# A change to a kernel

A Trainium2 kernel in raw Bass. Each change is traced through the code before it is run; then its result is given, and at the end why.

## The inputs

The reference program's inputs, by name, type and shape:

~~~text
x: float32 [8, 2048, 64]
adj: int32 [2048, 2048]
L0_gnn_W_w: float32 [64, 64]
L0_gnn_W_b: float32 [64]
L0_gnn_a: float32 [128, 2048]
L1_gnn_Wh: float32 [4, 64, 64]
L1_gnn_bh: float32 [4, 64]
L1_gnn_Wo: float32 [64, 256]
L1_gnn_bo: float32 [64]
L1_gnn_gamma: float32 [64]
L1_gnn_beta: float32 [64]
~~~

## The kernel

This version passes the check below. Parts that the changes do not touch are left out, as marked.

~~~python
from contextlib import ExitStack, contextmanager
import concourse.bass as bass
from concourse import mybir
ALU = mybir.AluOpType
ACT = mybir.ActivationFunctionType
AX = mybir.AxisListType
F32 = mybir.dt.float32
F16 = mybir.dt.float16
BF16 = mybir.dt.bfloat16
I32 = mybir.dt.int32
U32 = mybir.dt.uint32
P = 128
B, N, D = 8, 2048, 64
H = 4
NT = N // P
BD = B * D
BANK = 512
SCALE = 32768.0
MASKED_SCORE = 1e16
EPS = 1e-5
LAYER1 = B * H
INSTANCES = LAYER1 + B
OPERAND_DMAS = 6
G = 4
UNITS = B * NT // G
FINISH_STEPS = 42
FLUSH = 5
LOG_SCALE = 10.397207708399179
OWN = 3 * BANK
HALF = NT // 2 * D
def build(nc, x, adj, w0, b0, a, wh, bh, wo, bo, gamma, beta, out):
    ctx = ExitStack()
    with ctx:
        def sb(name, shape, dt):
            return ctx.enter_context(nc.sbuf_tensor(name, shape, dt))
        def dram(name, shape, dt):
            return nc.dram_tensor(name, shape, dt, kind="Internal").ap()
        made = {}
        def sem(name):
            if name not in made:
                made[name] = ctx.enter_context(nc.semaphore(name))
            return made[name]
        hT_d = dram("hT_d", [INSTANCES * P, N], F16)
        h_d = dram("h_d", [P, INSTANCES, NT * P], F16)
        z_d = dram("z_d", [P, LAYER1, NT * P], F16)
        mask = sb("mask", [P, NT * N], BF16)
        xs = sb("xs", [P, B * NT * D], F32)
        x_btc = xs[:, :].rearrange("p (b t c) -> p b t c", b=B, t=NT)
        ident = sb("ident", [P, P], F32)
        ident16 = sb("ident16", [P, P], BF16)
        ident_h = sb("ident_h", [P, P], F16)
# ... lines 52 to 64 left out
        scores = sb("scores", [P, 2, N], F32)
        probs = sb("probs", [P, 2, N], F32)
        probsT = sb("probsT", [P, 2, 2, 4, BANK], F16)
        probsT_hi, probsT_lo = probsT[:, 0], probsT[:, 1]
        mask_slot = sb("mask_slot", [P, 2, N], BF16)
        outs = sb("outs", [P, 2, NT * D], F32)
        scratch = sb("scratch", [P, NT * D], F32)
        z_parts = scratch[:, :].bitcast(F16)
        neg_max0 = sb("neg_max0", [P, 2], F32)
        neg_max = sb("neg_max", [P, 2], F32)
        row_sum = sb("row_sum", [P, 2, NT], F32)
        row_inv = sb("row_inv", [P, 2, NT], F32)
# ... lines 77 to 89 left out
        high = probs[:, :, :].rearrange("p u n -> p (u n)").bitcast(BF16).rearrange("p (u n w) -> p u n w", u=2, w=2)[:, :, :, 1]
        highT = probsT[:, 0].rearrange("p u k n -> p u (k n)").bitcast(BF16)
        lowT = probsT[:, 1].rearrange("p u k n -> p u (k n)")
        low = mask_slot[:, :, :].bitcast(F16)
        shifted_max = sb("shifted_max", [P, 2], F32)
        ps = ctx.enter_context(nc.psum_tensor("ps", [P, 8, BANK], F32))
        block = ctx.enter_context(nc.Block())
        def pair(ap):
            return ap.rearrange("p (b c) -> p b c", c=D)
        def attention(first, last, eng, step, peeled=2):
            def apart(instance, parity, tiles, fresh):
                for t in tiles:
                    def tile(lag, t=t):
                        if t >= lag:
                            return parity, t - lag
                        return None if fresh else (1 - parity, NT + t - lag)
                    step((instance - LAYER1) * NT + t, t % 2, instance, t, parity, tile)
            def head(instance, parity, fresh=False):
                apart(instance, parity, range(2), fresh)
            def body(instance, parity, fresh=False):
                apart(instance, parity, range(2, peeled), fresh)
                with strided(eng, peeled, NT, 2) as t:
                    for u in range(2):
                        step((instance - LAYER1) * NT + t + u, u, instance, t + u, parity, lambda lag: (parity, t + u - lag))
            head(first, 0, True)
            body(first, 0, True)
            head(first + 1, 1)
            with strided(eng, first, last - 2, 2) as i:
                for k in range(2):
                    body(i + k + 1, 1 - k)
                    head(i + k + 2, k)
            body(last - 1, 1)
            for t in range(NT, NT + 3):
                step((last - 1 - LAYER1) * NT + t, t % 2, last - 1, None, 1, lambda lag: (1, t - lag) if t - lag < NT else None)
        def unrolled(eng, step):
            def run(i, p, fresh=False):
                for t in range(NT):
                    def back(lag, t=t):
                        if t >= lag:
                            return i, p, t - lag
                        return None if fresh else (i - 1, 1 - p, NT + t - lag)
                    step(i * NT + t, i, t, p, back)
            run(0, 0, True)
            with eng.Fori(0, LAYER1 // 2 - 1) as r:
                run(r * 2 + 1, 1)
                run(r * 2 + 2, 0)
            run(LAYER1 - 1, 1)
            for t in range(NT, NT + FLUSH):
                step((LAYER1 - 1) * NT + t, LAYER1, t, 0, lambda lag: (LAYER1 - 1, 1, t - lag) if t - lag < NT else None)
        @contextmanager
        def strided(eng, first, end, by):
            with eng.Fori(first // by, end // by) as i:
                yield i * by
        def col(ap, i, w=1):
            return ap[:, i * w:(i + 1) * w] if isinstance(i, int) else ap[:, bass.ts(i, w)]
        def gate(eng, name):
            eng.sem_inc(sem(f"{name}_gate"), 1)
        def since(eng, s, n):
            if not (isinstance(n, int) and n <= 0):
                eng.wait_ge(s, n)
        def stage16(buffer, u, at, n):
            return buffer[:, u, at // 2:(at + n) // 2].bitcast(F16)
        def x_parts(u):
            return stage16(scores, u, 0, G * P).rearrange("p (s k c) -> p s k c", s=G, k=2)
        def xT_parts(u):
            return stage16(scores, u, G * P, G * P)
        def z_in(u):
            return stage16(scores, u, 0, H * G * P)
        def zT_parts(u):
            return stage16(scores, u, H * G * P // 2 * 2, H * G * P)
        def h_parts(u):
            return stage16(probs, u, 0, H * G * P)
        def hT_parts(u):
            return stage16(probs, u, H * G * P, H * G * P)
        def banks16(bank, n):
            return ps[:, bank:bank + n, :].rearrange("p a n -> p (a n)").bitcast(F16)
        def outs_free(eng, instance):
            since(eng, sem("outs_taken"), instance - 1)
        def units(eng, step):
            step(0, 0)
            step(1, 1)
            with strided(eng, 2, UNITS - 2, 2) as k:
                for u in range(2):
                    step(k + u, u)
            step(UNITS - 2, 0)
            step(UNITS - 1, 1)
        def within(k):
            return not isinstance(k, int) or 0 <= k < UNITS
        ones16 = k_both[:, 1, 0:P]
        TURN_BANK = (4, 5, 6, 5)
        def high_bank(half):
            return ps[:, 4 + half, :].bitcast(BF16)
        def turns(g, u):
            return (g - u) * 8 + 16
        def out_slot(tt):
            return ps[:, 6 + tt // 4 % 2, tt % 4 * D:(tt % 4 + 1) * D]
        def value_sum(u):
            return scores[:, u, N // 2:N]
        def value_parts(u):
            return outs[:, u, :].bitcast(F16)
        def products(u):
            return ps[:, 2 + 2 * u:4 + 2 * u, :].rearrange("p a n -> p (a n)").rearrange("p (s h d) -> p s h d", s=G, h=H)
        def by_tiles(parts, part):
            return parts.rearrange("p (h s k d) -> p s h k d", h=H, s=G, k=2)[:, :, :, part, :]
        def tile_part(u, part):
            return h_parts(u)[:, 0:G * P].rearrange("p (s k d) -> p s k d", s=G, k=2)[:, :, part, :]
        def stores(k, u):
            return (k - u) * 8
        def half_x1(c):
            return col(xs, c, HALF)
        def half_out(b, half):
            return out[b].rearrange("(p t) c -> p (t c)", t=NT)[:, half * HALF:(half + 1) * HALF]
# ... lines 202 to 208 left out
            def grid(ap):
                return ap.rearrange("p (t c) -> p t c", c=D)
            def over_features(ap):
                return ap.rearrange("p (t o) -> p t o", o=1).to_broadcast([P, NT // 2, D])
            def row(k):
                return rows[:, k:k + 1, :].to_broadcast([P, NT // 2, D])
# ... lines 215 to 220 left out
            def signal(what, instruction, n):
                instruction.then_inc(sem(f"{name}_{what}"), 1)
                eng.wait_ge(sem(f"{name}_{what}"), n)
                gate(eng, name)
# ... lines 225 to 256 left out
                eng.sem_inc(sem("outs_taken"), 1)
# ... lines 258 to 261 left out
        def _(sp):
# ... lines 263 to 274 left out
            def load_adj(t, u):
                sp.dma_start(adj_slot[:, u, :],
                             adj.rearrange("(p t) m -> p (t m)", t=NT)[:, bass.ts(t, N)]).then_inc(sem(f"adj_loaded{u}"), 16)
# ... lines 278 to 303 left out
            def load_part(i, parity, k):
                s = sem(f"operands{parity}")
                if k == 5:
                    sp.dma_start(v_parts[:, parity, :], h_d[:, i, :] if isinstance(i, int) else h_d[:, bass.ds(i, 1), :]).then_inc(s, 16)
                    return
                to, half, part, rows_ = ((q_head, 0, 0, D), (q_tail, 0, 1, D), (k_both, 0, 0, P), (q_head, 1, 0, D), (q_tail, 1, 1, D))[k]
                at = i * P + part * D
                sp.dma_start(to[half * D:half * D + rows_, parity, :],
                             hT_d[at:at + rows_, :] if isinstance(i, int) else hT_d[bass.ds(at, rows_), :]).then_inc(s, 16)
            for i in range(2):
                for k in range(OPERAND_DMAS):
                    load_part(i, i, k)
            def step(g, u, instance, t, parity, tile):
                if t is None:
                    return
                if not (isinstance(g, int) and g == 0):
                    sp.wait_ge(sem("l2_masked1"), g)
                    gate(sp, "sp")
                sp.dma_start(mask_slot[:, 1 - u, :], col(mask, (t + 1) % NT, N)).then_inc(sem(f"mask_staged{1 - u}"), 16)
                k = t - 2 if isinstance(t, int) else OPERAND_DMAS
                if 0 <= k < OPERAND_DMAS and more(instance):
                    if k == 0:
                        sp.wait_ge(sem("l2_weighed"), (instance - LAYER1) * NT)
                        gate(sp, "sp")
                    load_part(instance + 1, 1 - parity, k)
            def more(instance):
                return not isinstance(instance, int) or instance not in (0, LAYER1 - 1, LAYER1, INSTANCES - 1)
            def store_z(i):
                sp.wait_ge(sem("outs_taken"), i + 1)
                gate(sp, "sp")
                sp.dma_start(z_d[:, i, :] if isinstance(i, int) else z_d[:, bass.ds(i, 1), :], z_parts).then_inc(sem("z_stored"), 16)
            def layer1_step(g, i, t, p, back):
                if t == 3 and not isinstance(i, int):
                    sp.wait_ge(sem("weighed"), i * NT)
                    gate(sp, "sp")
                    for k in range(OPERAND_DMAS):
                        load_part(i + 1, 1 - p, k)
                if t == 5 and not (isinstance(i, int) and i == 0):
                    store_z(i - 1)
                if back(2):
                    sp.wait_ge(sem("low_head"), g - 1)
                    gate(sp, "sp")
                    sp.wait_ge(sem("low_rest"), g - 1)
                    gate(sp, "sp")
                    since(sp, sem("weighed"), g - 3)
                    gate(sp, "sp")
                    sp.dma_start_transpose(lowT[:, t % 2, :].rearrange("p (c q) -> p c q", q=P), low[:, t % 2, :]).then_inc(sem(f"low_turned{t % 2}"), 16)
            unrolled(sp, layer1_step)
            store_z(LAYER1 - 1)
            sp.wait_ge(sem("z_stored"), 16 * LAYER1)
            def load_z(b, j):
                sp.dma_start(z_in(j % 2).rearrange("p (h n) -> p h n", h=H),
                             z_d[:, b * H:(b + 1) * H, j * G * P:(j + 1) * G * P] if isinstance(b, int) else
                             z_d[:, bass.ts(b, H), j * G * P:(j + 1) * G * P]).then_inc(sem(f"z_in{j % 2}"), 16)
            load_z(0, 0)
            load_z(0, 1)
            def serve_units(b, last):
                for j in range(NT // G):
                    u = j % 2
                    k = b * (NT // G) + j
                    if not (last and j >= 2):
                        sp.wait_ge(sem("p2_zT"), k + 1)
                        load_z(b + j // 2, (j + 2) % (NT // G))
                    sp.wait_ge(sem("p2_lo"), k + 1)
                    sp.dma_start(h_d[:, LAYER1 + b, j * G * P:(j + 1) * G * P] if isinstance(b, int) else
                                 h_d[:, bass.ds(b + LAYER1, 1), j * G * P:(j + 1) * G * P],
                                 h_parts(u)[:, 0:G * P]).then_inc(sem(f"h2_stored{u}"), 16)
                    sp.wait_ge(sem("p2_hT"), k + 1)
                    sp.dma_start(hT_d[(LAYER1 + b) * P:(LAYER1 + b + 1) * P, j * G * P:(j + 1) * G * P] if isinstance(b, int) else
                                 hT_d[bass.ts(b + LAYER1, P), j * G * P:(j + 1) * G * P],
                                 hT_parts(u)[:, 0:G * P]).then_inc(sem(f"h2T_stored{u}"), 16)
# ... lines 375 to 390 left out
        def _(pool):
# ... lines 392 to 416 left out
            def part_step(k, u):
# ... lines 418 to 422 left out
                gate(pool, "pool")
                pool.tensor_tensor(x_parts(u)[:, :, 1, :], x1, x_parts(u)[:, :, 0, :], ALU.subtract).then_inc(sem("x1_lo"), 1)
            def value_step(k, u):
                pool.wait_ge(sem("p1_value"), k + 1)
                gate(pool, "pool")
                since(pool, sem(f"h_stored{u}"), stores(k, u))
                gate(pool, "pool")
                v = value_sum(u).rearrange("p (s h d) -> p s h d", s=G, h=H)
                pool.tensor_copy(by_tiles(value_parts(u), 0), v).then_inc(sem("p1_value_hi"), 1)
                pool.wait_ge(sem("p1_value_hi"), k + 1)
                gate(pool, "pool")
                pool.tensor_tensor(by_tiles(value_parts(u), 1), v, by_tiles(value_parts(u), 0), ALU.subtract).then_inc(sem("p1_value_lo"), 1)
            def p1_step(k, u):
                part_step(k, u)
                if within(k - 2):
                    value_step(k - 2, u)
            units(pool, p1_step)
            value_step(UNITS - 2, 0)
            value_step(UNITS - 1, 1)
            def split_z(i, p, k):
                n = i * 4 + k + 1
                z = outs[:, p, k * 4 * D:(k + 1) * 4 * D].rearrange("p (t d) -> p t d", t=4)
                parts = z_parts.rearrange("p (t k d) -> p t k d", t=NT, k=2)[:, k * 4:(k + 1) * 4]
                inverses = row_inv[:, p, k * 4:(k + 1) * 4].rearrange("p (t o) -> p t o", o=1).to_broadcast([P, 4, D])
                pool.wait_ge(sem("z_leaky"), n)
                gate(pool, "pool")
                pool.wait_ge(sem("inverse"), n)
                gate(pool, "pool")
                pool.tensor_tensor(z, z, inverses, ALU.mult).then_inc(sem("z_scaled"), 1)
                pool.wait_ge(sem("z_scaled"), n)
                gate(pool, "pool")
                if k == 0:
                    since(pool, sem("z_stored"), i * 16)
                    gate(pool, "pool")
                pool.tensor_copy(parts[:, :, 0, :], z).then_inc(sem("z_hi"), 1)
                pool.wait_ge(sem("z_hi"), n)
                gate(pool, "pool")
                pool.tensor_tensor(parts[:, :, 1, :], z, parts[:, :, 0, :], ALU.subtract).then_inc(sem("outs_taken" if k == 3 else "z_lo"), 1)
            def layer1_step(g, i, t, p, back):
                u = 1 - t % 2
                if back(1):
                    pool.wait_ge(sem("exp_done"), g)
                    gate(pool, "pool")
                    if back(3):
                        pool.wait_ge(sem(f"low_turned{u}"), turns(g - 3, u))
                        gate(pool, "pool")
                    pool.tensor_tensor(low[:, u, N - OWN:N], probs[:, u, N - OWN:N], high[:, u, N - OWN:N], ALU.subtract).then_inc(sem("low_rest"), 1)
                if back(5) and back(5)[2] % 4 == 3:
                    split_z(back(5)[0], back(5)[1], back(5)[2] // 4)
            unrolled(pool, layer1_step)
            def half_batch(b, u, half):
                c = 2 * b + half
                pool.wait_ge(sem("l2_out_copied"), b * NT + (half + 1) * (NT // 2))
                pool.wait_ge(sem("l2_inverse"), b * NT + (half + 1) * (NT // 2))
                gate(pool, "pool")
                finish(pool, c, u, half, "f")
                pool.dma_start(half_out(b, half), half_x1(c)).then_inc(sem("out_stored"), 16)
            pool.wait_ge(sem("z_stored"), 16 * LAYER1)
            with strided(pool, 0, B - 2, 2) as b:
                for u in range(2):
                    for half in range(2):
# ... lines 484 to 492 left out
        def _(pe):
# ... lines 494 to 575 left out
            def step(g, u, instance, t, parity, tile):
                def half(c):
                    since(pe, sem(f"l2_masked{c}"), g)
                    for q in range(2):
                        o = ps[:, 2 * c + q, :]
                        w = slice((2 * c + q) * BANK, (2 * c + q + 1) * BANK)
                        k = col(k_both[:, parity], t, P)
                        pe.matmul(o, k, q_head[:, parity, w], start=True, stop=False)
                        last = pe.matmul(o, k, q_tail[:, parity, w], start=False, stop=True)
                    last.then_inc(sem(f"l2_scores{c}"), 1)
                new, old = tile(1), tile(2)
                def turn(q, slot):
                    for j in range(4):
                        c = 4 * q + j
                        last = pe.matmul(ps[:, TURN_BANK[q], j * P:(j + 1) * P], probs[:, slot, c * P:(c + 1) * P], ident[:, :],
                                         start=(j == 0), stop=(j == 3), is_transpose=True, skip_group_check=True)
                    last.then_inc(sem(f"l2_turned{q}"), 1)
                def weigh(q, lag):
                    pe.wait_ge(sem(f"l2_part_lo{q}"), g - lag + 1)
                    slot, held = (u - lag) % 2, tile(lag)[0]
                    for j in range(4):
                        c = 4 * q + j
                        w, v, v_tail = slice(j * P, (j + 1) * P), slice(c * P, c * P + D), slice(c * P + D, (c + 1) * P)
                        hi, lo = probsT_hi[:, slot, q, w], probsT_lo[:, slot, q, w]
                        pe.matmul(ps[:, 7, 0:D], hi, v_parts[:, held, v], start=(c == 0), stop=False)
                        pe.matmul(ps[:, 7, 0:D], hi, v_parts[:, held, v_tail], start=False, stop=False)
                        last = pe.matmul(ps[:, 7, 0:D], lo, v_parts[:, held, v], start=False, stop=(c == NT - 1))
                    return last
                if t is not None:
                    if isinstance(t, int) and t == 0:
                        pe.wait_ge(sem(f"operands{parity}"), (instance - parity) * (8 * OPERAND_DMAS) + 16 * OPERAND_DMAS)
                    half(0)
                if old:
                    pe.wait_ge(sem("l2_part_lo1"), g - 1)
                    turn(3, u)
                if t is not None:
                    half(1)
                if new:
                    pe.wait_ge(sem("l2_exp_done"), g)
                    since(pe, sem("l2_part_lo0"), g - 1)
                    turn(0, 1 - u)
                if tile(3):
                    weigh(2, 3)
                    weigh(3, 3).then_inc(sem("l2_weighed"), 1)
                if new:
                    since(pe, sem("l2_part_lo3"), g - 1)
                    turn(1, 1 - u)
                    since(pe, sem("l2_part_lo2"), g - 1)
                    turn(2, 1 - u)
                if old:
                    since(pe, sem("l2_out_copied"), g - 2)
                    weigh(0, 2)
                    weigh(1, 2)
            def layer1_step(g, i, t, p, back):
                u = t % 2
                live = t < NT
                turning = back(2)
                if live and t == 0:
                    pe.wait_ge(sem(f"operands{p}"), (i - p) * (8 * OPERAND_DMAS) + 16 * OPERAND_DMAS)
                if back(4):
                    old, held, tt = back(4)
                    pe.wait_ge(sem(f"low_turned{u}"), turns(g - 4, u))
                    for c in range(NT):
                        added = pe.matmul(out_slot(tt), lowT[:, u, c * P:(c + 1) * P], v_parts[:, held, c * P:c * P + D],
                                          start=False, stop=(c == NT - 1))
                    added.then_inc(sem("weighed"), 1)
                if live:
                    since(pe, sem("masked0"), g)
                    since(pe, sem("masked1"), g)
                    for b in range(4):
                        rows_ = slice(b % 2 * D, (b % 2 + 1) * D)
                        pe.matmul(ps[:, b, :], q_head[rows_, p, t * P:(t + 1) * P], q_tail[rows_, p, b * BANK:(b + 1) * BANK], start=True, stop=False)
                for half in range(2):
                    if live:
                        for b in (2 * half, 2 * half + 1):
                            scored = pe.matmul(ps[:, b, :], k_both[:, p, t * P:(t + 1) * P], q_head[:, p, b * BANK:(b + 1) * BANK],
                                               start=False, stop=True)
                        scored.then_inc(sem(f"scores{half}"), 1)
                    if turning:
                        if half == 0:
                            pe.wait_ge(sem("exp_done"), g - 1)
                        since(pe, sem(f"high_copied{half}"), g - 2)
                        for j in range(8):
                            key = (8 * half + j) * P
                            flipped = pe.transpose(high_bank(half)[:, j * P:(j + 1) * P], high[:, u, key:key + P], ident16[:, :])
                        flipped.then_inc(sem(f"turned{half}"), 1)
                if back(3):
                    old, held, tt = back(3)
                    if tt % 4 == 0:
                        since(pe, sem("out_copied"), old * 4 + tt // 4 - 1)
                    for c in range(NT):
                        if c % 8 == 0:
                            pe.wait_ge(sem(f"high_copied{c // 8}"), g - 2)
                        w = highT[:, 1 - u, c * P:(c + 1) * P]
                        pe.matmul(out_slot(tt), w, v_parts[:, held, c * P:c * P + D], start=(c == 0), stop=False)
                        added = pe.matmul(out_slot(tt), w, v_parts[:, held, c * P + D:(c + 1) * P], start=False, stop=False)
                    added.then_inc(sem("high_weighed"), 1)
            unrolled(pe, layer1_step)
            def turn_z(k, u):
                pe.wait_ge(sem(f"z_in{u}"), (k - u) * 8 + 16)
                since(pe, sem("p2_zT_a"), k - 1)
                since(pe, sem("p2_zT_b"), k - 1)
                for c in range(H * G):
                    last = pe.transpose(banks16(2 * u, 2)[:, c * P:(c + 1) * P], z_in(u)[:, c * P:(c + 1) * P], ident_h[:, :])
                last.then_inc(sem("p2_zT"), 1)
            def turn_h2(k, u):
                pe.wait_ge(sem("p2_lo"), k + 1)
                since(pe, sem("p2_hT"), k - 1)
                for s in range(G):
                    last = pe.transpose(banks16(6 + u, 1)[:, s * P:(s + 1) * P], h_parts(u)[:, s * P:(s + 1) * P], ident_h[:, :])
                last.then_inc(sem("p2_turned"), 1)
            def p2_step(k, u):
                pe.wait_ge(sem("p2_zT_a"), k + 1)
                pe.wait_ge(sem("p2_zT_b"), k + 1)
                since(pe, sem("p2_lo"), k - 1)
                for s in range(G):
                    for h in range(H):
                        for part in range(2):
                            last = pe.matmul(ps[:, 4 + u, s * D:(s + 1) * D], zT_parts(u)[:, (h * G + s) * P:(h * G + s + 1) * P],
                                             w16[:, 1, part, h * D:(h + 1) * D],
                                             start=(h == 0 and part == 0), stop=(h == H - 1 and part == 1))
                last.then_inc(sem("p2_h"), 1)
                if within(k + 1):
                    turn_z(k + 1, 1 - u)
                if within(k - 1):
                    turn_h2(k - 1, 1 - u)
# ... lines 702 to 706 left out
        def _(act):
# ... lines 708 to 744 left out
            def step(g, u, instance, t, parity, tile):
                if isinstance(t, int) and t == 2:
                    outs_free(act, instance)
                if tile(1):
                    old, tt = tile(1)
                    act.wait_ge(sem("l2_masked1"), g)
                    since(act, sem("l2_turned3"), g - 2)
                    act.activation(probs[:, 1 - u, :], scores[:, 1 - u, :], ACT.Exp, bias=neg_max[:, 1 - u:2 - u], scale=-1.0,
                                   accum_out=col(row_sum[:, old], tt)).then_inc(sem("l2_exp_done"), 1)
                def head(q, slot, n):
                    act.wait_ge(sem(f"l2_turned{q}"), n)
                    act.activation(probsT_hi[:, slot, q, :], ps[:, TURN_BANK[q], :], ACT.Copy, scale=SCALE).then_inc(sem(f"l2_part_hi{q}"), 1)
                if tile(2):
                    head(3, u, g - 1)
                if tile(1):
                    head(0, 1 - u, g)
                if tile(3):
                    old, tt = tile(3)
                    act.wait_ge(sem("l2_weighed"), g - 2)
                    act.activation(col(outs[:, old], tt, D), ps[:, 7, 0:D], ACT.Copy, scale=1.0 / SCALE).then_inc(sem("l2_out_copied"), 1)
                if tile(1):
                    head(1, 1 - u, g)
                    head(2, 1 - u, g)
            def layer1_step(g, i, t, p, back):
                u = t % 2
                if back(1):
                    old, held, tt = back(1)
                    act.wait_ge(sem("max_shifted"), g)
                    since(act, sem("turned1"), g - 2)
                    since(act, sem("low_rest"), g - 2)
                    since(act, sem("low_head"), g - 2)
                    act.activation(probs[:, 1 - u, :], scores[:, 1 - u, :], ACT.Exp, bias=shifted_max[:, 1 - u:2 - u], scale=-1.0,
                                   accum_out=row_sum[:, held, tt:tt + 1]).then_inc(sem("exp_done"), 1)
                if back(4) and back(4)[2] % 4 == 3:
                    old, held, tt = back(4)
                    k = tt // 4
                    act.wait_ge(sem("weighed"), g - 3)
                    act.copy(outs[:, held, k * 4 * D:(k + 1) * 4 * D], ps[:, 6 + k % 2, 0:4 * D]).then_inc(sem("out_copied"), 1)
                if back(2):
                    since(act, sem("high_weighed"), g - 3)
                    act.wait_ge(sem("turned1"), g - 1)
                    act.copy(highT[:, u, N // 2:N], high_bank(1)).then_inc(sem("high_copied1"), 1)
            unrolled(act, layer1_step)
            def copy_zT(k, u):
                act.wait_ge(sem("p2_zT"), k + 1)
                since(act, sem("p2_h"), k - 1)
                act.copy(zT_parts(u)[:, 0:2 * G * P], banks16(2 * u, 1)).then_inc(sem("p2_zT_a"), 1)
            def p2_step(k, u):
                act.wait_ge(sem("p2_h"), k + 1)
                since(act, sem("p2_turned"), k - 1)
                since(act, sem(f"h2_stored{u}"), stores(k, u))
                act.copy(tile_part(u, 0), ps[:, 4 + u, 0:G * D].rearrange("p (s d) -> p s d", s=G)).then_inc(sem("p2_hi"), 1)
                if within(k + 1):
                    copy_zT(k + 1, 1 - u)
                if within(k - 1):
                    copy_h2T(k - 1, 1 - u)
            def copy_h2T(k, u):
                act.wait_ge(sem("p2_turned"), k + 1)
                since(act, sem(f"h2T_stored{u}"), stores(k, u))
                act.copy(hT_parts(u)[:, 0:G * P], banks16(6 + u, 1)[:, 0:G * P]).then_inc(sem("p2_hT"), 1)
            copy_zT(0, 0)
            units(act, p2_step)
            copy_h2T(UNITS - 1, 1)
            attention(LAYER1, INSTANCES, act, step, 4)
        @block.vector
        def _(dve):
# ... lines 811 to 845 left out
            def over(ap):
                return ap.rearrange("p (b o) -> p b o", o=1).to_broadcast([P, B, D])
# ... lines 848 to 911 left out
            def step(g, u, instance, t, parity, tile):
                def masked(c):
                    dve.wait_ge(sem(f"l2_scores{c}"), g + 1)
                    if c == 1:
                        dve.wait_ge(sem("l2_masked0"), g + 1)
                    w = slice(c * 2 * BANK, (c + 1) * 2 * BANK)
                    if c == 0:
                        dve.wait_ge(sem(f"mask_staged{u}"), (g - u) * 8 + 16)
                        since(dve, sem("l2_exp_done"), g - 1)
                    gate(dve, "dve")
                    start = 3.0e38 if c == 0 else neg_max0[:, u:u + 1]
                    dve.tensor_tensor_reduce(scores[:, u, w], ps[:, 2 * c:2 * c + 2, :].rearrange("p a n -> p (a n)"), mask_slot[:, u, w],
                                             -1.0, start, ALU.add, ALU.min,
                                             (neg_max0 if c == 0 else neg_max)[:, u:u + 1]).then_inc(sem(f"l2_masked{c}"), 1)
                def remainder(q, slot, n):
                    dve.wait_ge(sem(f"l2_part_hi{q}"), n)
                    dve.scalar_tensor_tensor(probsT_lo[:, slot, q, :], ps[:, TURN_BANK[q], :], SCALE, probsT_hi[:, slot, q, :],
                                             ALU.mult, ALU.subtract).then_inc(sem(f"l2_part_lo{q}"), 1)
                if t is not None:
                    masked(0)
                if tile(2):
                    remainder(3, u, g - 1)
                if t is not None:
                    masked(1)
                if tile(1):
                    for q in range(3):
                        remainder(q, 1 - u, g)
                if isinstance(t, int) and t == 1:
                    outs_free(dve, instance)
                if tile(1):
                    new, tt = tile(1)
                    dve.wait_ge(sem("l2_exp_done"), g)
                    dve.reciprocal(col(row_inv[:, new], tt), col(row_sum[:, new], tt)).then_inc(sem("l2_inverse"), 1)
            def layer1_step(g, i, t, p, back):
                u = t % 2
                if back(2):
                    dve.wait_ge(sem("turned0"), g - 1)
                    since(dve, sem("high_weighed"), g - 3)
                    dve.tensor_copy(highT[:, u, 0:N // 2], high_bank(0)).then_inc(sem("high_copied0"), 1)
                for c in range(2):
                    if t < NT:
                        dve.wait_ge(sem(f"scores{c}"), g + 1)
                        if c == 0:
                            since(dve, sem("exp_done"), g - 1)
                        else:
                            dve.wait_ge(sem("masked0"), g + 1)
                        gate(dve, "dve")
                        w = slice(c * 2 * BANK, (c + 1) * 2 * BANK)
                        start = 3.0e38 if c == 0 else neg_max0[:, u:u + 1]
                        dve.tensor_tensor_reduce(scores[:, u, w], ps[:, 2 * c:2 * c + 2, :].rearrange("p a n -> p (a n)"),
                                                 mask[:, t * N + c * 2 * BANK:t * N + (c + 1) * 2 * BANK], -1.0, start, ALU.add, ALU.min,
                                                 (neg_max0 if c == 0 else neg_max)[:, u:u + 1]).then_inc(sem(f"masked{c}"), 1)
                if back(5) and back(5)[2] % 4 == 3:
                    old, held, tt = back(5)
                    k = tt // 4
                    dve.wait_ge(sem("out_copied"), old * 4 + k + 1)
                    four = outs[:, held, k * 4 * D:(k + 1) * 4 * D]
                    dve.scalar_tensor_tensor(four, four, 0.2, four, ALU.mult, ALU.max).then_inc(sem("z_leaky"), 1)
                if t < NT:
                    dve.wait_ge(sem("masked1"), g + 1)
                    dve.tensor_scalar(shifted_max[:, u:u + 1], neg_max[:, u:u + 1], LOG_SCALE, None, ALU.add).then_inc(sem("max_shifted"), 1)
                if back(1):
                    dve.wait_ge(sem("exp_done"), g)
                    if back(3):
                        dve.wait_ge(sem(f"low_turned{1 - u}"), turns(g - 3, 1 - u))
                    dve.tensor_tensor(low[:, 1 - u, 0:N - OWN], probs[:, 1 - u, 0:N - OWN], high[:, 1 - u, 0:N - OWN],
                                      ALU.subtract).then_inc(sem("low_head"), 1)
                if back(2):
                    old, held, tt = back(2)
                    if tt % 4 == 3:
                        dve.reciprocal(row_inv[:, held, tt - 3:tt + 1], row_sum[:, held, tt - 3:tt + 1]).then_inc(sem("inverse"), 1)
            dve.wait_ge(sem("mask_ready"), NT)
            unrolled(dve, layer1_step)
            def copy_zT(k, u):
                dve.wait_ge(sem("p2_zT"), k + 1)
                since(dve, sem("p2_h"), k - 1)
                dve.tensor_copy(zT_parts(u)[:, 2 * G * P:4 * G * P], banks16(2 * u + 1, 1)).then_inc(sem("p2_zT_b"), 1)
            def p2_step(k, u):
                dve.wait_ge(sem("p2_hi"), k + 1)
                dve.tensor_tensor(tile_part(u, 1), ps[:, 4 + u, 0:G * D].rearrange("p (s d) -> p s d", s=G), tile_part(u, 0),
                                  ALU.subtract).then_inc(sem("p2_lo"), 1)
                if within(k + 1):
                    copy_zT(k + 1, 1 - u)
            copy_zT(0, 0)
            units(dve, p2_step)
            attention(LAYER1, INSTANCES, dve, step)
            dve.wait_ge(sem("l2_out_copied"), B * NT)
# ... lines 999 to 1001 left out
_INS = ['x', 'adj', 'L0_gnn_W_w', 'L0_gnn_W_b', 'L0_gnn_a', 'L1_gnn_Wh', 'L1_gnn_bh', 'L1_gnn_Wo', 'L1_gnn_bo',
        'L1_gnn_gamma', 'L1_gnn_beta']
def kernel(**inputs):
# ... lines 1005 to 1010 left out
    for name in _INS:
        v = _np.ascontiguousarray(inputs[name])
        arrays[f"in_{name}"] = v
        args.append(nc.dram_tensor(f"in_{name}", v.shape, _mybir.dt.from_np(v.dtype), kind="ExternalInput").ap())
    args.append(nc.dram_tensor("out_0", (B, N, D), F32, kind="ExternalOutput").ap())
# ... lines 1016 to 1019 left out
~~~

## The check

Each version is built for the chip and then run in the instruction-level simulator with its race detector on. The run must end, and the outputs must be finite and agree with the reference within bounds. A version can fail by a data race, a semaphore race, a deadlock, NaN or inf, wrong values, a read of memory that it has not written, or a refusal by the build. The simulator fills memory that was never written with NaN and refuses most reads of bytes that still belong to an earlier tile.

## Change 1, to the kernel above

~~~diff
--- before.py
+++ after.py
@@ -26,7 +26,6 @@
 FINISH_STEPS = 42
 FLUSH = 5
 LOG_SCALE = 10.397207708399179
-OWN = 3 * BANK
 HALF = NT // 2 * D
 def build(nc, x, adj, w0, b0, a, wh, bh, wo, bo, gamma, beta, out):
     ctx = ExitStack()
@@ -42,7 +41,7 @@
             return made[name]
         hT_d = dram("hT_d", [INSTANCES * P, N], F16)
         h_d = dram("h_d", [P, INSTANCES, NT * P], F16)
-        z_d = dram("z_d", [P, LAYER1, NT * P], F16)
+        z_d = dram("z_d", [P, LAYER1, NT * D], F32)
         mask = sb("mask", [P, NT * N], BF16)
         xs = sb("xs", [P, B * NT * D], F32)
         x_btc = xs[:, :].rearrange("p (b t c) -> p b t c", b=B, t=NT)
@@ -69,7 +68,6 @@
         mask_slot = sb("mask_slot", [P, 2, N], BF16)
         outs = sb("outs", [P, 2, NT * D], F32)
         scratch = sb("scratch", [P, NT * D], F32)
-        z_parts = scratch[:, :].bitcast(F16)
         neg_max0 = sb("neg_max0", [P, 2], F32)
         neg_max = sb("neg_max", [P, 2], F32)
         row_sum = sb("row_sum", [P, 2, NT], F32)
@@ -130,9 +128,11 @@
                         return None if fresh else (i - 1, 1 - p, NT + t - lag)
                     step(i * NT + t, i, t, p, back)
             run(0, 0, True)
-            with eng.Fori(0, LAYER1 // 2 - 1) as r:
-                run(r * 2 + 1, 1)
-                run(r * 2 + 2, 0)
+            run(1, 1)
+            run(2, 0)
+            with nc.Fori(0, LAYER1 // 2 - 2, engines=(eng.engine,), hint_back_edge=True) as r:
+                run(r * 2 + 3, 1)
+                run(r * 2 + 4, 0)
             run(LAYER1 - 1, 1)
             for t in range(NT, NT + FLUSH):
                 step((LAYER1 - 1) * NT + t, LAYER1, t, 0, lambda lag: (LAYER1 - 1, 1, t - lag) if t - lag < NT else None)
@@ -154,7 +154,13 @@
         def xT_parts(u):
             return stage16(scores, u, G * P, G * P)
         def z_in(u):
+            return outs[:, u, :]
+        def z_split(u, part):
+            return stage16(scores, u, 0, H * G * P).rearrange("p (c k d) -> p c k d", k=2, d=D)[:, :, part, :]
+        def z_parts(u):
             return stage16(scores, u, 0, H * G * P)
+        def z_columns(u):
+            return z_in(u).rearrange("p (c d) -> p c d", d=D)
         def zT_parts(u):
             return stage16(scores, u, H * G * P // 2 * 2, H * G * P)
         def h_parts(u):
@@ -164,7 +170,7 @@
         def banks16(bank, n):
             return ps[:, bank:bank + n, :].rearrange("p a n -> p (a n)").bitcast(F16)
         def outs_free(eng, instance):
-            since(eng, sem("outs_taken"), instance - 1)
+            since(eng, sem("outs_taken"), instance - LAYER1 - 1)
         def units(eng, step):
             step(0, 0)
             step(1, 1)
@@ -328,33 +334,39 @@
                     load_part(instance + 1, 1 - parity, k)
             def more(instance):
                 return not isinstance(instance, int) or instance not in (0, LAYER1 - 1, LAYER1, INSTANCES - 1)
-            def store_z(i):
-                sp.wait_ge(sem("outs_taken"), i + 1)
+            def store_z(i, p):
+                sp.wait_ge(sem("out_copied"), i * 4 + 4)
                 gate(sp, "sp")
-                sp.dma_start(z_d[:, i, :] if isinstance(i, int) else z_d[:, bass.ds(i, 1), :], z_parts).then_inc(sem("z_stored"), 16)
+                sp.dma_start(z_d[:, i, :] if isinstance(i, int) else z_d[:, bass.ds(i, 1), :], outs[:, p, :]).then_inc(sem(f"z_stored{p}"), 16)
             def layer1_step(g, i, t, p, back):
-                if t == 3 and not isinstance(i, int):
-                    sp.wait_ge(sem("weighed"), i * NT)
-                    gate(sp, "sp")
-                    for k in range(OPERAND_DMAS):
-                        load_part(i + 1, 1 - p, k)
-                if t == 5 and not (isinstance(i, int) and i == 0):
-                    store_z(i - 1)
-                if back(2):
-                    sp.wait_ge(sem("low_head"), g - 1)
-                    gate(sp, "sp")
-                    sp.wait_ge(sem("low_rest"), g - 1)
-                    gate(sp, "sp")
-                    since(sp, sem("weighed"), g - 3)
-                    gate(sp, "sp")
-                    sp.dma_start_transpose(lowT[:, t % 2, :].rearrange("p (c q) -> p c q", q=P), low[:, t % 2, :]).then_inc(sem(f"low_turned{t % 2}"), 16)
+                u = t % 2
+                for half in range(2):
+                    if back(2):
+                        sp.wait_ge(sem(f"low{half}"), g - 1)
+                        gate(sp, "sp")
+                        if half == 0:
+                            since(sp, sem("weighed"), g - 3)
+                            gate(sp, "sp")
+                        w = slice(half * N // 2, (half + 1) * N // 2)
+                        sp.dma_start_transpose(lowT[:, u, w].rearrange("p (c q) -> p c q", q=P), low[:, u, w]).then_inc(sem(f"low_turned{half}{u}"), 16)
+                k = t - 3
+                if 0 <= k < OPERAND_DMAS and not (isinstance(i, int) and i in (0, LAYER1 - 1, LAYER1)):
+                    if k == 0:
+                        sp.wait_ge(sem("high_weighed"), i * NT)
+                        gate(sp, "sp")
+                        sp.wait_ge(sem("weighed"), i * NT)
+                        gate(sp, "sp")
+                    load_part(i + 1, 1 - p, k)
+                if t == 10 and not (isinstance(i, int) and i == 0):
+                    store_z(i - 1, 1 - p)
             unrolled(sp, layer1_step)
-            store_z(LAYER1 - 1)
-            sp.wait_ge(sem("z_stored"), 16 * LAYER1)
+            store_z(LAYER1 - 1, 1)
+            for u in range(2):
+                sp.wait_ge(sem(f"z_stored{u}"), 8 * LAYER1)
             def load_z(b, j):
                 sp.dma_start(z_in(j % 2).rearrange("p (h n) -> p h n", h=H),
-                             z_d[:, b * H:(b + 1) * H, j * G * P:(j + 1) * G * P] if isinstance(b, int) else
-                             z_d[:, bass.ts(b, H), j * G * P:(j + 1) * G * P]).then_inc(sem(f"z_in{j % 2}"), 16)
+                             z_d[:, b * H:(b + 1) * H, j * G * D:(j + 1) * G * D] if isinstance(b, int) else
+                             z_d[:, bass.ts(b, H), j * G * D:(j + 1) * G * D]).then_inc(sem(f"z_in{j % 2}"), 16)
             load_z(0, 0)
             load_z(0, 1)
             def serve_units(b, last):
@@ -362,7 +374,7 @@
                     u = j % 2
                     k = b * (NT // G) + j
                     if not (last and j >= 2):
-                        sp.wait_ge(sem("p2_zT"), k + 1)
+                        sp.wait_ge(sem("p2_zlo"), k + 1)
                         load_z(b + j // 2, (j + 2) % (NT // G))
                     sp.wait_ge(sem("p2_lo"), k + 1)
                     sp.dma_start(h_d[:, LAYER1 + b, j * G * P:(j + 1) * G * P] if isinstance(b, int) else
@@ -439,37 +451,23 @@
             units(pool, p1_step)
             value_step(UNITS - 2, 0)
             value_step(UNITS - 1, 1)
-            def split_z(i, p, k):
-                n = i * 4 + k + 1
-                z = outs[:, p, k * 4 * D:(k + 1) * 4 * D].rearrange("p (t d) -> p t d", t=4)
-                parts = z_parts.rearrange("p (t k d) -> p t k d", t=NT, k=2)[:, k * 4:(k + 1) * 4]
-                inverses = row_inv[:, p, k * 4:(k + 1) * 4].rearrange("p (t o) -> p t o", o=1).to_broadcast([P, 4, D])
-                pool.wait_ge(sem("z_leaky"), n)
-                gate(pool, "pool")
-                pool.wait_ge(sem("inverse"), n)
-                gate(pool, "pool")
-                pool.tensor_tensor(z, z, inverses, ALU.mult).then_inc(sem("z_scaled"), 1)
-                pool.wait_ge(sem("z_scaled"), n)
-                gate(pool, "pool")
-                if k == 0:
-                    since(pool, sem("z_stored"), i * 16)
-                    gate(pool, "pool")
-                pool.tensor_copy(parts[:, :, 0, :], z).then_inc(sem("z_hi"), 1)
-                pool.wait_ge(sem("z_hi"), n)
-                gate(pool, "pool")
-                pool.tensor_tensor(parts[:, :, 1, :], z, parts[:, :, 0, :], ALU.subtract).then_inc(sem("outs_taken" if k == 3 else "z_lo"), 1)
             def layer1_step(g, i, t, p, back):
                 u = 1 - t % 2
                 if back(1):
                     pool.wait_ge(sem("exp_done"), g)
                     gate(pool, "pool")
-                    if back(3):
-                        pool.wait_ge(sem(f"low_turned{u}"), turns(g - 3, u))
-                        gate(pool, "pool")
-                    pool.tensor_tensor(low[:, u, N - OWN:N], probs[:, u, N - OWN:N], high[:, u, N - OWN:N], ALU.subtract).then_inc(sem("low_rest"), 1)
-                if back(5) and back(5)[2] % 4 == 3:
-                    split_z(back(5)[0], back(5)[1], back(5)[2] // 4)
+                    for half in range(2):
+                        if back(3):
+                            pool.wait_ge(sem(f"low_turned{half}{u}"), turns(g - 3, u))
+                            gate(pool, "pool")
+                        w = slice(half * N // 2, (half + 1) * N // 2)
+                        pool.tensor_tensor(low[:, u, w], probs[:, u, w], high[:, u, w], ALU.subtract).then_inc(sem(f"low{half}"), 1)
             unrolled(pool, layer1_step)
+            def p2_step(k, u):
+                pool.wait_ge(sem("p2_zhi"), k + 1)
+                gate(pool, "pool")
+                pool.tensor_tensor(z_split(u, 1), z_columns(u), z_split(u, 0), ALU.subtract).then_inc(sem("p2_zlo"), 1)
+            units(pool, p2_step)
             def half_batch(b, u, half):
                 c = 2 * b + half
                 pool.wait_ge(sem("l2_out_copied"), b * NT + (half + 1) * (NT // 2))
@@ -477,7 +475,6 @@
                 gate(pool, "pool")
                 finish(pool, c, u, half, "f")
                 pool.dma_start(half_out(b, half), half_x1(c)).then_inc(sem("out_stored"), 16)
-            pool.wait_ge(sem("z_stored"), 16 * LAYER1)
             with strided(pool, 0, B - 2, 2) as b:
                 for u in range(2):
                     for half in range(2):
@@ -634,8 +631,9 @@
                     pe.wait_ge(sem(f"operands{p}"), (i - p) * (8 * OPERAND_DMAS) + 16 * OPERAND_DMAS)
                 if back(4):
                     old, held, tt = back(4)
-                    pe.wait_ge(sem(f"low_turned{u}"), turns(g - 4, u))
                     for c in range(NT):
+                        if c % 8 == 0:
+                            pe.wait_ge(sem(f"low_turned{c // 8}{u}"), turns(g - 4, u))
                         added = pe.matmul(out_slot(tt), lowT[:, u, c * P:(c + 1) * P], v_parts[:, held, c * P:c * P + D],
                                           start=False, stop=(c == NT - 1))
                     added.then_inc(sem("weighed"), 1)
@@ -672,11 +670,11 @@
                     added.then_inc(sem("high_weighed"), 1)
             unrolled(pe, layer1_step)
             def turn_z(k, u):
-                pe.wait_ge(sem(f"z_in{u}"), (k - u) * 8 + 16)
+                pe.wait_ge(sem("p2_zlo"), k + 1)
                 since(pe, sem("p2_zT_a"), k - 1)
                 since(pe, sem("p2_zT_b"), k - 1)
                 for c in range(H * G):
-                    last = pe.transpose(banks16(2 * u, 2)[:, c * P:(c + 1) * P], z_in(u)[:, c * P:(c + 1) * P], ident_h[:, :])
+                    last = pe.transpose(banks16(2 * u, 2)[:, c * P:(c + 1) * P], z_parts(u)[:, c * P:(c + 1) * P], ident_h[:, :])
                 last.then_inc(sem("p2_zT"), 1)
             def turn_h2(k, u):
                 pe.wait_ge(sem("p2_lo"), k + 1)
@@ -771,15 +769,9 @@
                     old, held, tt = back(1)
                     act.wait_ge(sem("max_shifted"), g)
                     since(act, sem("turned1"), g - 2)
-                    since(act, sem("low_rest"), g - 2)
-                    since(act, sem("low_head"), g - 2)
+                    since(act, sem("low1"), g - 2)
                     act.activation(probs[:, 1 - u, :], scores[:, 1 - u, :], ACT.Exp, bias=shifted_max[:, 1 - u:2 - u], scale=-1.0,
                                    accum_out=row_sum[:, held, tt:tt + 1]).then_inc(sem("exp_done"), 1)
-                if back(4) and back(4)[2] % 4 == 3:
-                    old, held, tt = back(4)
-                    k = tt // 4
-                    act.wait_ge(sem("weighed"), g - 3)
-                    act.copy(outs[:, held, k * 4 * D:(k + 1) * 4 * D], ps[:, 6 + k % 2, 0:4 * D]).then_inc(sem("out_copied"), 1)
                 if back(2):
                     since(act, sem("high_weighed"), g - 3)
                     act.wait_ge(sem("turned1"), g - 1)
@@ -798,11 +790,19 @@
                     copy_zT(k + 1, 1 - u)
                 if within(k - 1):
                     copy_h2T(k - 1, 1 - u)
+                if within(k + 2):
+                    head_z(k + 2, u)
             def copy_h2T(k, u):
                 act.wait_ge(sem("p2_turned"), k + 1)
                 since(act, sem(f"h2T_stored{u}"), stores(k, u))
                 act.copy(hT_parts(u)[:, 0:G * P], banks16(6 + u, 1)[:, 0:G * P]).then_inc(sem("p2_hT"), 1)
+            def head_z(k, u):
+                act.wait_ge(sem("p2_leaky"), k + 1)
+                since(act, sem("p2_zT"), k - 1)
+                act.copy(z_split(u, 0), z_columns(u)).then_inc(sem("p2_zhi"), 1)
+            head_z(0, 0)
             copy_zT(0, 0)
+            head_z(1, 1)
             units(act, p2_step)
             copy_h2T(UNITS - 1, 1)
             attention(LAYER1, INSTANCES, act, step, 4)
@@ -944,10 +944,6 @@
                     dve.reciprocal(col(row_inv[:, new], tt), col(row_sum[:, new], tt)).then_inc(sem("l2_inverse"), 1)
             def layer1_step(g, i, t, p, back):
                 u = t % 2
-                if back(2):
-                    dve.wait_ge(sem("turned0"), g - 1)
-                    since(dve, sem("high_weighed"), g - 3)
-                    dve.tensor_copy(highT[:, u, 0:N // 2], high_bank(0)).then_inc(sem("high_copied0"), 1)
                 for c in range(2):
                     if t < NT:
                         dve.wait_ge(sem(f"scores{c}"), g + 1)
@@ -961,25 +957,28 @@
                         dve.tensor_tensor_reduce(scores[:, u, w], ps[:, 2 * c:2 * c + 2, :].rearrange("p a n -> p (a n)"),
                                                  mask[:, t * N + c * 2 * BANK:t * N + (c + 1) * 2 * BANK], -1.0, start, ALU.add, ALU.min,
                                                  (neg_max0 if c == 0 else neg_max)[:, u:u + 1]).then_inc(sem(f"masked{c}"), 1)
-                if back(5) and back(5)[2] % 4 == 3:
-                    old, held, tt = back(5)
-                    k = tt // 4
-                    dve.wait_ge(sem("out_copied"), old * 4 + k + 1)
-                    four = outs[:, held, k * 4 * D:(k + 1) * 4 * D]
-                    dve.scalar_tensor_tensor(four, four, 0.2, four, ALU.mult, ALU.max).then_inc(sem("z_leaky"), 1)
                 if t < NT:
                     dve.wait_ge(sem("masked1"), g + 1)
                     dve.tensor_scalar(shifted_max[:, u:u + 1], neg_max[:, u:u + 1], LOG_SCALE, None, ALU.add).then_inc(sem("max_shifted"), 1)
-                if back(1):
-                    dve.wait_ge(sem("exp_done"), g)
-                    if back(3):
-                        dve.wait_ge(sem(f"low_turned{1 - u}"), turns(g - 3, 1 - u))
-                    dve.tensor_tensor(low[:, 1 - u, 0:N - OWN], probs[:, 1 - u, 0:N - OWN], high[:, 1 - u, 0:N - OWN],
-                                      ALU.subtract).then_inc(sem("low_head"), 1)
                 if back(2):
+                    dve.wait_ge(sem("turned0"), g - 1)
+                    since(dve, sem("high_weighed"), g - 3)
+                    dve.tensor_copy(highT[:, u, 0:N // 2], high_bank(0)).then_inc(sem("high_copied0"), 1)
                     old, held, tt = back(2)
                     if tt % 4 == 3:
+                        dve.wait_ge(sem("exp_done"), g - 1)
                         dve.reciprocal(row_inv[:, held, tt - 3:tt + 1], row_sum[:, held, tt - 3:tt + 1]).then_inc(sem("inverse"), 1)
+                if back(4) and back(4)[2] % 4 == 3:
+                    old, held, tt = back(4)
+                    k = tt // 4
+                    dve.wait_ge(sem("weighed"), g - 3)
+                    dve.wait_ge(sem("inverse"), old * 4 + k + 1)
+                    if k == 0:
+                        since(dve, sem(f"z_stored{held}"), (old - held) * 8)
+                    dve.tensor_tensor(outs[:, held, k * 4 * D:(k + 1) * 4 * D].rearrange("p (t d) -> p t d", d=D),
+                                      ps[:, 6 + k % 2, 0:4 * D].rearrange("p (t d) -> p t d", d=D),
+                                      row_inv[:, held, k * 4:(k + 1) * 4].rearrange("p (t o) -> p t o", o=1).to_broadcast([P, 4, D]),
+                                      ALU.mult).then_inc(sem("out_copied"), 1)
             dve.wait_ge(sem("mask_ready"), NT)
             unrolled(dve, layer1_step)
             def copy_zT(k, u):
@@ -992,6 +991,13 @@
                                   ALU.subtract).then_inc(sem("p2_lo"), 1)
                 if within(k + 1):
                     copy_zT(k + 1, 1 - u)
+                if within(k + 2):
+                    leaky_z(k + 2, u)
+            def leaky_z(k, u):
+                dve.wait_ge(sem(f"z_in{u}"), (k - u) * 8 + 16)
+                dve.scalar_tensor_tensor(z_in(u), z_in(u), 0.2, z_in(u), ALU.mult, ALU.max).then_inc(sem("p2_leaky"), 1)
+            leaky_z(0, 0)
+            leaky_z(1, 1)
             copy_zT(0, 0)
             units(dve, p2_step)
             attention(LAYER1, INSTANCES, dve, step)
~~~

### Trace

1. The diff in order.
 - `OWN` goes; `z_d` becomes F32 `[P, 32, 1024]`; the `z_parts` view of `scratch` goes.
 - `unrolled`: instances 0, 1, 2 are peeled, then a 14-trip `nc.Fori`, then 31.
 - `z_in` moves to `outs[:, u]`; `z_split`, `z_parts(u)` lie over `scores`; `z_columns` views `z_in`.
 - `outs_free` subtracts LAYER1.
 - SP: stores from `outs`, semaphores `z_stored0/1`, two half transposes with `low0/1` and `low_turned{half}{u}`, loads spread over t=3..8, store at t=10, `load_z` waits on `p2_zlo`.
 - Pool: `split_z` goes, all of `low` in two halves, new `p2_step`, the wait on `z_stored` goes.
 - PE: per-half `low_turned` wait; `turn_z` reads `z_parts(u)` after `p2_zlo`.
 - Act: waits on `low1` only, the copy out of PSUM goes, `head_z` arrives.
 - DVE: high copy moves after masking, low part goes, `out_copied` is now a multiply, `leaky_z` arrives.

2. Instance coverage. `Fori(0, LAYER1 // 2 - 2)` has r=0..13, giving 3,4 up to 29,30; with 0,1,2 and 31 all 32 appear once. Parities are 1,0,1,0 as before, and `back` in `run(r * 2 + 3, 1)` names r*2+2 with parity 0, which `run(2, 0)` used. The keyword `hint_back_edge` on `nc.Fori` is a builder matter that no printed line settles.

3. Operand loads. Before, the loop instances 1..30 loaded 2..31. Now i=1,2 as ints and 3..30 pass `i in (0, LAYER1 - 1, LAYER1)`, so again 2..31, six each at t=3..8. PE waits for (i-p)*48+96: i=2 gives 192, two batches of 96. Are the old operands still in use? `high_weighed` >= i*NT and `weighed` >= i*NT cover every tile of i-1, and SP at g=16i+3 already needs `weighed` >= g-3 = 16i. No added blocking.

4. Half transposes. SP at g serves tile g-2. `low0`, `low1` >= g-1 cover that tile. `lowT[u]` last held tile g-4; `since(sp, sem("weighed"), g - 3)` covers tile g-4, and half 1 is issued after that wait. PE at g waits for `turns(g - 4, u)` on each half before c=0 and c=8; keys c*128 under 1024 belong to half 0. Tile 0: PE g=4, u=0, value (4-4-0)*8+16=16. Tile 2: g=6, 32. Correct. Can two DMAs in flight fill one count? Tile g's low half is written only after Pool has waited for tile g-2's half, so no. Both transposes come from SP, and the Trainium skill's DMA page finds corruption between different streams only; no second transposing stream is printed.

5. Pool low. Tile g-1, slot 1-t%2, waits `exp_done` >= g and `low_turned{half}{u}` for tile g-3, the same parity. At g=3 that is (0-0)*8+16. The range is now the full 2048 columns. Act overwrites `probs[1-u]` after `low1` >= g-2, tile g-3. Is `low0` then complete? Each Q7 core works through its own instructions in order, and completion requires all cores (GPSIMD reference), so `low1` complete implies `low0`'s reads over. DVE no longer reads `probs`, so dropping `low_head` leaves no reader uncovered.

6. DVE's lost wait `exp_done` >= g. Overwriting `scores[u]` and `shifted_max[u]` needs the exp of tile g-2, count g-1; `since(dve, sem("exp_done"), g - 1)` is still there. The reciprocal reads `row_sum` columns tt-3..tt at back(2); the new `dve.wait_ge(sem("exp_done"), g - 1)` covers tile g-2.

7. Could the moved high copy deadlock? DVE g: `scores0` g+1 comes early in PE step g. `scores1` comes after the half 0 transposes, which wait `exp_done` >= g-1 (Act step g-1, needing `max_shifted` g-1 from DVE step g-2) and `high_copied0` >= g-2 (DVE step g-1). Then `turned0` >= g-1 comes from PE step g. PE step g+1 wants `masked1` g+1, already given. No cycle. `highT[u]` overwrite waits `high_weighed` >= g-3, tile g-4.

8. The multiply. First trip g=7: old=0, tt=3, k=0, `weighed` >= 4, `inverse` >= 1 (given at g=5), no z_stored wait. It reads bank 6, columns 0:256, as [P,4,64]; one PSUM input, SBUF output, legal. Is PE in that bank? At g=7 PE goes on with tile 4, bank 7. Bank 6 restarts at tile 8, PE g=11, after `out_copied` >= 1, which DVE g=7 gives. Last: tt=15 of instance 31 at t=19, inside the flush to t=20, count 128. `start=True` for a tile comes after the previous tile's low matmuls, as the step places back(4) before back(3).

9. `outs` reuse in layer 1. Instance 2, k=0 waits `z_stored0` >= 16: the store of 0, made by SP at i=1, t=10, after `out_copied` >= 4 (DVE g=19). Instance 3 waits `z_stored1` >= 16. Middle: old=10 waits 80, five even stores. Last: `store_z(30, 0)` at i=31, `store_z(31, 1)` after, and each semaphore reaches 256 = 8*32. Both are awaited before `load_z`.

10. Layout of z. `outs` columns are (t d). A load takes j*256..+256 for four heads, 1024 fp32, exactly one `outs` slot. `z_columns` gives c=h*4+s, 16 by 64; `z_split` is 2048/(2*64)=16 by 64. `z_parts(u)` column block c holds hi then lo, which `(h * G + s)` in the PE matmul expects. Scaling by the positive inverse before leaky equals scaling after it. The bytes are scores floats 0..1023, with `zT_parts` at 1024..2047: disjoint.

11. Phase 2 ordering. Unit K: `z_in{u}` → leaky → `p2_zhi` → `p2_zlo` → transposes. Counts: K=0 16, K=2 32. `head_z(K)` overwrites `z_split` after `p2_zT` >= K-1, unit K-2; Pool inherits this through `p2_zhi`. `load_z` for K+2 waits `p2_zlo` >= K+1, after Pool's, Act's and DVE's use.

12. Phase 2 cycle? Act: head 0, zT 0, head 1, step 0 with zT 1 then head 2. Head 2 needs leaky 2 in DVE step 0, and load 2 from SP j=0 after `p2_zlo` 1. Load 3 follows SP's wait `p2_hT` >= 1, supplied by Act step 1 before `head_z(3)`; PE's `turn_h2(0)` follows `turn_z(2)`, whose head was in Act step 0. In general load k+2 needs `copy_h2T(k-1)`, which precedes `head_z(k+2)`. The last head is unit 31, at k=29; `within` stops 30 and 31. Closed.

13. First writes across phases. Act's `head_z` over `scores` follows its own exps. The write of `probs` waits `p2_h`, hence `p2_zlo`, hence Pool's last subtract. Bank 0..3 transposes follow DVE's leaky, hence its last masking. Banks 6,7 follow `out_copied`. The earlier `value_parts` in `outs` precede `weighed` through `operands`, the chain Act's removed copy also had; the store waits themselves are partly left out.

14. `outs_taken`. Layer 1 used to add 32; now only the `finish` line increments. Instance 34 waits 1 instead of 33, instance 33 waits 0. The 32 subtracted matches. Pool's removed `z_stored` wait guarded `scratch`, which no layer 1 DMA reads now. Layer 2's `row_inv` had Pool as reader; now DVE alone. Semaphore names grow by about two; no SBUF is added.

15. Forecast. No printed line yields a fault. The riskiest new access is the F32 z load into `outs` where layer 1 results lay, closed by the waits `z_stored{u}` >= 8*LAYER1 and later `p2_zlo`. What remains open is the new loop call's form and the left-out uses of renamed semaphores. A pass is expected.

Verdict before the run: it passes the check (chance of passing: 84 in 100).

### Result

The version passed the check. It also gave the right result on a Trainium2 chip.

## Why change 1 passed

A near version deadlocked:

~~~text
DeadlockException: Deadlock detected!
simulate(): machine quiescent with 6 timeline(s) still parked — deadlock:
  Core 0: ACT waits for DVE, DVE waits for SP, SP waits for ACT.
  The program has branches, so an instruction said to be still to come may never run.
  Core 0: ACT is stuck at I-16199 (EventSemaphore, just before kernel.py:802): p2_leaky (Sem214) is 3 and must be >= 4. DVE I-18959 (TensorScalarPtr, kernel.py:998) would add 1, but DVE is stuck at it; 2 more instructions would add to it.
[cut]
~~~

From that version to this one:

~~~diff
--- before.py
+++ after.py
@@ -171,5 +171,5 @@
             return ps[:, bank:bank + n, :].rearrange("p a n -> p (a n)").bitcast(F16)
         def outs_free(eng, instance):
-            since(eng, sem("outs_taken"), instance - 1)
+            since(eng, sem("outs_taken"), instance - LAYER1 - 1)
         def units(eng, step):
             step(0, 0)
@@ -789,8 +789,8 @@
                 if within(k + 1):
                     copy_zT(k + 1, 1 - u)
+                if within(k - 1):
+                    copy_h2T(k - 1, 1 - u)
                 if within(k + 2):
                     head_z(k + 2, u)
-                if within(k - 1):
-                    copy_h2T(k - 1, 1 - u)
             def copy_h2T(k, u):
                 act.wait_ge(sem("p2_turned"), k + 1)
~~~

The easiest place to break is the second phase, where SP, DVE and Act form a ring. In the near version `p2_step` on Act called `head_z(k + 2, u)` before `copy_h2T(k - 1, 1 - u)`. At k=1, `head_z(3, 1)` waits for `p2_leaky` >= 4. `leaky_z(3, 1)` on DVE waits for `z_in1` >= 32, and so for the load of unit 3. SP issues that load in iteration j=1, after the `p2_hT` >= 1 wait that ends j=0. The increment comes from `copy_h2T(0, 0)`, which stood behind the blocked `head_z` in Act's program order.

The message fits: ACT waits for DVE, DVE for SP, SP for ACT, with `p2_leaky` at 3 and needing 4. It names I-16199 and I-18959 for the first link. The semaphores of the other two links are not in the printed part and come from the code.

In this version `copy_h2T(k - 1, 1 - u)` runs first. Its `p2_turned` input needs PE's `turn_z(k + 1)`, whose head was issued one Act step earlier, so `p2_hT` reaches k before Act blocks in `head_z(k + 2, u)`. The other line that differs, in `outs_free`, removes a separate fault that the near run never reached: with layer 1 no longer adding to `outs_taken`, the wait for 31 at instance 32 could not have been met. The deciding rule comes from the code: a wait must not precede, on one engine, the increment its supplier needs. The simulator pass settles nothing about the chip; the separate chip run gave the right result.

The trace in hindsight. Step 12 decided it: it followed load 3 back to `p2_hT` >= 1 and found the supplying copy "before `head_z(3)`", which is exactly the order the near version had reversed.

Step 14 is false in "Layer 2's `row_inv` had Pool as reader; now DVE alone." The removed Pool reader was `split_z`, in layer 1. In layer 2, `half_batch` on Pool still waits for `l2_inverse` before the left-out body of `finish`, so Pool's reading there is not removed by this change.

Step 15 ranked the z load as the riskiest access, while the near run points to the ordering of step 12. Steps 13 and 14 rested partly on left-out lines. The result settles that the builder takes the new `nc.Fori` call, left open in steps 2 and 15.

To carry over. When a change adds a prefetch stage to an engine's pipelined step, follow its wait through every supplier back to that same engine, and check that the increment the chain needs is issued before the new wait.
